# A change to a kernel

A Trainium2 kernel in raw Bass. Each change is traced through the code before it is run; then its result is given, and at the end why.

## The inputs

From the reference program:

~~~python
kernel_name = 'mk_decoder_preln_d4_seqx_r8_af9fd2'
~~~

The reference program's inputs, by name, type and shape:

~~~text
x: float32 [4, 256, 128]
ctx_768: float32 [4, 1601, 96]
mask_BxS_bf1: bool [4, 256]
mask_BxS2_bf1: bool [4, 1601]
L0_attn_Wq: float32 [128, 128]
L0_attn_Wk: float32 [128, 128]
L0_attn_Wv: float32 [128, 128]
L0_attn_Wo: float32 [128, 128]
L0_attn_ln_g: float32 [128]
L0_attn_ln_b: float32 [128]
L0_attn_head_scales: float32 [8]
L0_attn_head_dirs: float32 [8, 3]
L0_xattn_Wq: float32 [128, 1024]
L0_xattn_Wk: float32 [96, 1024]
L0_xattn_Wv: float32 [96, 1024]
L0_xattn_Wout: float32 [1024, 128]
L0_xattn_bout: float32 [128]
L0_ffn_w1: float32 [512, 128]
L0_ffn_b1: float32 [512]
L0_ffn_w2: float32 [128, 512]
L0_ffn_b2: float32 [128]
L1_attn_W_qkv: float32 [384, 128]
L1_attn_W_out: float32 [128, 128]
L1_xattn_Wq: float32 [128, 128]
L1_xattn_bq: float32 [128]
L1_xattn_Wk: float32 [96, 128]
L1_xattn_bk: float32 [128]
L1_xattn_Wv: float32 [96, 128]
L1_xattn_bv: float32 [128]
L1_xattn_Wo: float32 [128, 128]
L1_xattn_bo: float32 [128]
L1_ffn_gate_w: float32 [16, 128]
L1_ffn_w1: float32 [16, 128, 512]
L1_ffn_w2: float32 [16, 512, 128]
L2_attn_Wq1: float32 [128, 128]
L2_attn_Wq2: float32 [128, 128]
L2_attn_Wk1: float32 [128, 128]
L2_attn_Wk2: float32 [128, 128]
L2_attn_Wv: float32 [128, 256]
L2_attn_Wc: float32 [256, 128]
L2_attn_lq1: float32 [16, 8]
L2_attn_lk1: float32 [16, 8]
L2_attn_lq2: float32 [16, 8]
L2_attn_lk2: float32 [16, 8]
L2_xattn_Wq: float32 [128, 128]
L2_xattn_Wk: float32 [96, 128]
L2_xattn_Wv: float32 [96, 128]
L2_xattn_W_film_in: float32 [128, 256]
L2_xattn_b_film_in: float32 [256]
L2_xattn_W_film_out: float32 [128, 256]
L2_xattn_b_film_out: float32 [256]
L2_xattn_g_norm_in: float32 [128]
L2_xattn_b_norm_in: float32 [128]
L2_xattn_g_norm_out: float32 [128]
L2_xattn_b_norm_out: float32 [128]
L2_xattn_g_ffn: float32 [128]
L2_xattn_b_ffn: float32 [128]
L2_xattn_W1: float32 [128, 512]
L2_xattn_b1: float32 [512]
L2_xattn_W2: float32 [512, 128]
L2_xattn_b2: float32 [128]
L2_xattn_log_dt: float32 [128]
L2_xattn_A_re: float32 [128, 64]
L2_xattn_A_im: float32 [128, 64]
L2_xattn_C_re: float32 [128, 64]
L2_xattn_C_im: float32 [128, 64]
L2_xattn_D_skip: float32 [128]
L2_xattn_mod_gate: float32 []
L2_ffn_conv_w: float32 [128, 128, 3]
L2_ffn_conv_b: float32 [128]
L2_ffn_wqkv: float32 [384, 128]
L2_ffn_bqkv: float32 [384]
L2_ffn_wo: float32 [128, 128]
L2_ffn_bo: float32 [128]
L2_ffn_ln1_g: float32 [128]
L2_ffn_ln1_b: float32 [128]
L2_ffn_gate_w: float32 [128, 8]
L2_ffn_gate_b: float32 [8]
L2_ffn_w1: float32 [8, 128, 512]
L2_ffn_b1: float32 [8, 512]
L2_ffn_w2: float32 [8, 512, 128]
L2_ffn_b2: float32 [8, 128]
L2_ffn_ln2_g: float32 [128]
L2_ffn_ln2_b: float32 [128]
L3_attn_ln1_w: float32 [128]
L3_attn_ln1_b: float32 [128]
L3_attn_ln2_w: float32 [128]
L3_attn_ln2_b: float32 [128]
L3_attn_modr_w1: float32 [128, 32]
L3_attn_modr_b1: float32 [32]
L3_attn_modr_w2: float32 [32, 1]
L3_attn_modr_b2: float32 [1]
L3_attn_m_in_w: float32 [128, 512]
L3_attn_m_conv_w: float32 [256, 4]
L3_attn_m_conv_b: float32 [256]
L3_attn_m_xproj_w: float32 [256, 33]
L3_attn_m_out_w: float32 [256, 128]
L3_attn_moe_r_w: float32 [128, 8]
L3_attn_moe_r_b: float32 [8]
L3_attn_moe_w1: float32 [8, 128, 512]
L3_attn_moe_b1: float32 [8, 512]
L3_attn_moe_w2: float32 [8, 512, 128]
L3_attn_moe_b2: float32 [8, 128]
L3_xattn_W_d2v: float32 [128, 96]
L3_xattn_b_d2v: float32 [128]
L3_xattn_W_img: float32 [128, 128]
L3_xattn_b_img: float32 [128]
L3_xattn_W_txt: float32 [128, 128]
L3_xattn_b_txt: float32 [128]
L3_xattn_W_att0: float32 [64, 128]
L3_xattn_b_att0: float32 [64]
L3_xattn_W_att1: float32 [64, 128]
L3_xattn_b_att1: float32 [64]
L3_xattn_W_f1: float32 [512, 256]
L3_xattn_b_f1: float32 [512]
L3_xattn_W_f2: float32 [128, 512]
L3_xattn_b_f2: float32 [128]
L3_ffn_ln1_g: float32 [128]
L3_ffn_ln1_b: float32 [128]
L3_ffn_ln2_g: float32 [128]
L3_ffn_ln2_b: float32 [128]
L3_ffn_Wq: float32 [128, 128]
L3_ffn_bq: float32 [128]
L3_ffn_Wk: float32 [128, 128]
L3_ffn_bk: float32 [128]
L3_ffn_Wv: float32 [128, 128]
L3_ffn_bv: float32 [128]
L3_ffn_Wo: float32 [128, 128]
L3_ffn_bo: float32 [128]
L3_ffn_Wr: float32 [128, 8]
L3_ffn_br: float32 [8]
L3_ffn_e_w1: float32 [8, 128, 512]
L3_ffn_e_b1: float32 [8, 512]
L3_ffn_e_w2: float32 [8, 512, 128]
L3_ffn_e_b2: float32 [8, 128]
~~~

## The kernel

This version passes the check below. Parts that the changes do not touch are left out, as marked.

~~~python
from contextlib import ExitStack, contextmanager
import concourse.bass as bass
import numpy as np
from concourse import mybir
F32 = mybir.dt.float32
BF16 = mybir.dt.bfloat16
U8 = mybir.dt.uint8
I32 = mybir.dt.int32
ALU = mybir.AluOpType
ACT = mybir.ActivationFunctionType
X = mybir.AxisListType.X
RADD = bass.bass_isa.ReduceOp.add
RMAX = bass.bass_isa.ReduceOp.max
P = 128
B, S, C = 4, 256, 128
TILES = B * S // P
TPB = S // P
N = B * S
CTX, CD = 1601, 96
JT = (CTX + P - 1) // P
# ... lines 21 to 27 left out
        self.nc, self.ctx, self.dram = nc, ctx, dram
        self.turn = 0
        self.banks = [[ctx.enter_context(nc.semaphore(f"bank{b}_signal{i}")) for i in range(SIGNALS)]
                      for b in range(2)]
# ... lines 32 to 35 left out
        self.ident = self.sb("identity", [P, P])
        self.identb = self.sb("identity_bf16", [P, P], BF16)
        self.future = self.sb("future_keys", [P, P], BF16)
        self.keep = self.sb("past_or_present", [P, P])
# ... lines 40 to 50 left out
        self.ps = ctx.enter_context(nc.psum_tensor("banks", [P, 8, 512], F32))
    def sb(self, name, shape, dt=F32, ctx=None):
        return (ctx or self.ctx).enter_context(self.nc.sbuf_tensor(name, shape, dt))
# ... lines 54 to 73 left out
        self.engine, self.done, self.n = engine, done, 0
# ... lines 75 to 150 left out
def to_columns(k, src, dstT, gain=None, shift=None):
    with k.stage() as (block, signal):
        turned = signal()
        @block.tensor
        def _(pe):
            for t in range(TILES):
                pe.transpose(k.ps[:, t // 4, (t % 4) * P:(t % 4 + 1) * P], src[:, t, :], k.ident[:]).then_inc(turned, 1)
# ... lines 158 to 167 left out
def normalise_columns(k, src, rows, dstT, gain=None, shift=None, column_gain=None, column_shift=None, eps=1e-5, values=None):
    shared = ACT_TILES if gain is None else ()
    mine = [t for t in range(TILES) if t not in shared]
    with k.stage() as (block, signal):
# ... lines 172 to 177 left out
        def _(pe):
            for t in range(TILES):
# ... lines 180 to 183 left out
                pe.transpose(k.ps[:, t // 4, (t % 4) * P:(t % 4 + 1) * P], rows[:, t, :], k.ident[:]).then_inc(turned, 1)
# ... lines 185 to 296 left out
def self_attention(k, ctx_name, qT, kT, v, y, heads, dv, causal=True):
# ... lines 298 to 306 left out
    with ExitStack() as ctx:
# ... lines 308 to 311 left out
        rden = k.sb(ctx_name + "_reciprocal_sums", [P, TILES, heads], ctx=ctx)
        with k.stage() as (block, signal):
            scanned, reduced, turned, shifted, scored, exped, summed, copied, upright, recip, normed, cleared = (signal() for _ in range(12))
# ... lines 315 to 328 left out
            def _(pe):
                def scan(u):
                    if u:
                        pe.wait_ge(shifted, u)
# ... lines 333 to 346 left out
                def score(u):
                    pe.wait_ge(shifted, u + 1)
# ... lines 349 to 370 left out
                def values(u):
# ... lines 372 to 378 left out
                    mm.then_inc(summed, 1)
# ... lines 380 to 389 left out
                for t in range(TILES):
                    for g in range(groups):
                        mm = pe.transpose(k.ps[:, t, g * P:(g + 1) * P], yT[:, t, g, :], k.ident[:])
                    mm.then_inc(upright, 1)
            @block.scalar
            def _(act):
                for u, (b, g, segments) in enumerate(units):
                    act.wait_ge(scored, u + 1)
                    if u >= 2:
                        act.wait_ge(summed, u - 1)
                    act.activation(probs[:, u % 2], k.ps[:, 4:8, 0:width], ACT.Exp).then_inc(exped, 1)
                    act.wait_ge(summed, u + 1)
                    first, n = b * TPB + segments[0][0], len(segments)
                    act.copy(yT[:, first:first + n, g, :], k.ps[:, 4:4 + n, spare]).then_inc(copied, 1)
            @block.vector
            def _(dve):
                dve.memset(low[:], 0.0).then_inc(cleared, 1)
                dve.wait_ge(cleared, 1)
                for u, (b, g, segments) in enumerate(units):
# ... lines 409 to 418 left out
                    it = segments[0][0]
                    dve.tensor_tensor(qs[:, u % 2, 0:n * P].rearrange("p (s j) -> p s j", j=P),
                                      qT[:, g, b * S + it * P:b * S + (it + n) * P].rearrange("p (s j) -> p s j", j=P),
                                      k.ps[:, 0:n, spare], ALU.add).then_inc(shifted, 1)
                for t in range(TILES):
                    dve.wait_ge(upright, t + 1)
                    o = k.ps[:, t, 0:BOTH].rearrange("p (h e) -> p h e", e=32)
                    dve.reciprocal(rden[:, t, :], o[:, :, dv]).then_inc(recip, 1)
                    dve.wait_ge(recip, t + 1)
                    dve.tensor_tensor(y[:, t], o[:, :, 0:dv], rden[:, t, :, None].broadcast_to([P, heads, dv]), ALU.mult).then_inc(normed, 1)
# ... lines 429 to 445 left out
    return (pad_heads(np.tile(t, (1, 4)).astype(np.float32), d, 1).T for t in (cos, sin))
# ... lines 447 to 527 left out
    H, d, G = 8, 16, 2
# ... lines 529 to 559 left out
def rotated_columns(k, w, plain, q, kk, scale, values):
    G, HALF = plain.shape[1], 512
# ... lines 562 to 629 left out
def layer2_attention(k):
    H, d, G = 16, 8, 4
    LAMBDA = 0.8 - 0.6 * float(np.exp(-0.3))
    with ExitStack() as ctx:
# ... lines 634 to 650 left out
        with k.stage() as (block, signal):
            own, sums, exps, var_ready, sd_ready = (signal() for _ in range(5))
            @block.scalar
            def _(act):
                act.wait_ge(sums, 1)
# ... lines 656 to 659 left out
            def _(dve):
# ... lines 661 to 664 left out
                dve.tensor_reduce(ls[:, 0:2, :], lam[:, 0:2], X, ALU.add).then_inc(sums, 1)
# ... lines 666 to 694 left out
    both = [("T", i) for i in items] + [("rows", r) for r in rows]
# ... lines 696 to 752 left out
RING = 11
# ... lines 754 to 765 left out
def attend_all_places(k, c1, rows1, fold_q, fold_v, bufs):
    ring, top, folded_top, greatest, q1, first, yT, gap, recip = bufs
    with k.stage() as (block, signal):
        scored, copied, shifted, exped, summed = (signal() for _ in range(5))
        maxed, half_fold, joined, folded, placed = (signal() for _ in range(5))
        queried, query_placed, differed, weighed = (signal() for _ in range(4))
        evacuated, combined, totalled, divided, mixed, added = (signal() for _ in range(6))
        @block.tensor
        def _(pe):
# ... lines 775 to 791 left out
            def values(s):
# ... lines 793 to 800 left out
                mm.then_inc(summed, 1)
# ... lines 802 to 807 left out
            def mix(n):
                pe.wait_ge(divided, n + 1)
# ... lines 810 to 827 left out
        def _(act):
            def query(n):
# ... lines 830 to 832 left out
                act.copy(q1[:, n % 2, :], k.ps[0:CD, 7, :]).then_inc(query_placed, 1)
            def exponentials(s):
                js = GROUP[s][1]
                act.wait_ge(shifted, s + 1)
# ... lines 837 to 842 left out
            def take(s):
                js = GROUP[s][1]
                for p in range(2):
                    act.wait_ge(scored, 2 * s + p + 1)
                    if s >= RING:
                        act.wait_ge(summed, s - RING + 1)
                    pair = js[2 * p:2 * p + 2]
                    r = height(pair[-1])
                    act.copy(ring[0:r, s % RING, 2 * p:2 * p + len(pair), :], k.ps[0:r, 2 * p:2 * p + len(pair), :]).then_inc(copied, 1)
# ... lines 852 to 866 left out
        def _(dve):
            made = [0]
            behind = [0, 0]
            def shift(s):
# ... lines 871 to 879 left out
                ins.then_inc(shifted, 1)
            def maximum(s, p):
# ... lines 882 to 894 left out
                dve.tensor_tensor(o, before, ring[0:r, s % RING, 2 * p:2 * p + m, :], ALU.max).then_inc(maxed, 1)
# ... lines 896 to 909 left out
            def differ(n):
# ... lines 911 to 913 left out
                dve.tensor_tensor(gap[:], greatest[0:CW, 0, :], greatest[0:CW, 1, :], ALU.subtract).then_inc(differed, 1)
            def evacuate(n):
                dve.wait_ge(summed, LAST[2 * n] + 1)
                dve.wait_ge(weighed, n + 1)
                dve.tensor_tensor(first[:], k.ps[0:CW, 4, :], gap[:], ALU.mult).then_inc(evacuated, 1)
            def combine(n):
                dve.wait_ge(summed, LAST[2 * n + 1] + 1)
# ... lines 921 to 924 left out
            def divide(n):
                dve.wait_ge(totalled, n + 1)
                dve.reciprocal(recip[:], k.ps[:, 7, 0:4]).then_inc(divided, 1)
            def add(n):
                dve.wait_ge(mixed, n + 1)
                dve.wait_ge(divided, n + 1)
# ... lines 931 to 959 left out
        def _(pool):
            for u in range(UNITS):
                pool.wait_ge(folded, u + 1)
                if u >= 2:
                    pool.wait_ge(shifted, LAST[u - 2] + 1)
                    pool.wait_ge(differed, u // 2)
                pool.partition_all_reduce(greatest[:, u % 2, :], folded_top[:], P, RMAX).then_inc(placed, 1)
# ... lines 967 to 1014 left out
def layer0_context(k):
    with k.ahead, ExitStack() as ctx:
# ... lines 1017 to 1019 left out
        bufs = (k.sb("L0x_ring", [P, RING, 4, 512], ctx=ctx), k.sb("L0x_maxima", [P, 2, 2, 512], ctx=ctx),
# ... lines 1021 to 1038 left out
ITEMS = [(it, c, h) for it in range(TPB) for c in range(4) for h in range(4)]
# ... lines 1040 to 1063 left out
def attend_clipped(k, w, qT, context, c_sum, marks, limit, pick, y, arrived, bufs):
    d, H, G = 8, 16, 4
    k_rows, kT, v, probs, floor, mx, nm, low, qs, yT, rden = bufs
    U = len(X_UNITS)
    with k.stage() as (block, signal):
        scanned, reduced, gathered, clamped, turned, shifted = (signal() for _ in range(6))
        filled, taken, clipped, summed, copied, spread_keys, cleared = (signal() for _ in range(7))
        summed_context, upright, recip, normed = (signal() for _ in range(4))
# ... lines 1072 to 1094 left out
        def _(pe):
            def scan(m):
# ... lines 1097 to 1100 left out
                if burst == 0 and u:
                    pe.wait_ge(shifted, u)
                if m:
                    pe.wait_ge(reduced, m)
                for i, item in enumerate(BURSTS[burst]):
                    it, c, h = ITEMS[item]
# ... lines 1107 to 1114 left out
            def fill(slot):
# ... lines 1116 to 1126 left out
                elif kind == "floor":
                    pe.wait_ge(shifted, at + 1)
# ... lines 1129 to 1138 left out
            def values(p):
# ... lines 1140 to 1150 left out
                mm.then_inc(summed, 1)
# ... lines 1152 to 1173 left out
            for t in range(TILES):
                for g in range(G):
                    mm = pe.transpose(k.ps[:, t, g * P:(g + 1) * P], yT[:, t, g, :], k.ident[:])
                mm.then_inc(upright, 1)
        @block.scalar
        def _(act):
            def take(slot):
# ... lines 1181 to 1186 left out
                elif kind == "values":
                    if at == 1:
                        act.wait_ge(cleared, 4)
                    if at >= 2:
                        act.wait_ge(summed, PAIR[JT * G * (at - 1) - 1] + 1)
                    full = JT - 1
                    act.copy(v[:, at % 2, 0:full, :, 0:d], k.ps[:, 3:7, :].rearrange("p a (j h e) -> p (a j) h e", h=H, e=d)[:, 0:full])
                    act.copy(v[0:JLAST, at % 2, full, :, 0:d], k.ps[0:JLAST, 6, 0:P].rearrange("p (h e) -> p h e", h=H)).then_inc(taken, 1)
                elif kind == "floor":
                    if at >= 2:
                        act.wait_ge(clipped, JT * (at - 1))
                    act.activation(floor[:, at % 2, :].rearrange("p (h q) -> p h q", h=4), k.ps[:, 3:7, 0:S], ACT.Exp, bias=limit[:]).then_inc(taken, 1)
                else:
                    r, m = height(PAIRS[at][0] % JT), len(PAIRS[at])
                    if at >= 2:
                        act.wait_ge(summed, at - 1)
# ... lines 1203 to 1205 left out
            def copy(u):
                b, g = X_UNITS[u]
                act.wait_ge(summed, PAIR[JT * (u + 1) - 1] + 1)
                act.copy(yT[:, TPB * b:TPB * (b + 1), g, :], k.ps[:, 7, 0:S].rearrange("p (t j) -> p t j", t=TPB)).then_inc(copied, 1)
# ... lines 1210 to 1226 left out
        def _(dve):
# ... lines 1228 to 1239 left out
            def add(u):
                b, g = X_UNITS[u]
                dve.wait_ge(turned, u + 1)
                if u >= 2:
                    dve.wait_ge(taken, SLOT[("pair", PAIR[JT * (u - 1) - 1])] + 1)
                dve.tensor_tensor(qs[:, u % 2, :].rearrange("p (t j) -> p t j", t=TPB),
                                  qT[:, g, b * S:(b + 1) * S].rearrange("p (t j) -> p t j", t=TPB), k.ps[:, 0:TPB, 0:P], ALU.add).then_inc(shifted, 1)
# ... lines 1247 to 1274 left out
            for t in range(TILES):
                dve.wait_ge(upright, t + 1)
                o = k.ps[:, t, :].rearrange("p (h e) -> p h e", e=32)
                dve.reciprocal(rden[:, t, :], o[:, :, d]).then_inc(recip, 1)
                dve.wait_ge(recip, t + 1)
                dve.tensor_tensor(y[:, t], o[:, :, 0:d], rden[:, t, :, None].broadcast_to([P, H, d]), ALU.mult).then_inc(normed, 1)
def layer1_context(k):
    H, d, G = 16, 8, 4
    with ExitStack() as ctx:
# ... lines 1284 to 1303 left out
        bufs = (k.sb("L1x_k_rows", [P, CTX], ctx=ctx), kT, v, probs,
# ... lines 1305 to 1452 left out
def ternary_layers(k, w, qT, t1, t2, h, hq, small, square, s2):
    F = 4
    down = small[:, 4:8]
    with k.stage() as (block, signal):
        product, biased, active, squared, greatest, own, ms, root = (signal() for _ in range(8))
# ... lines 1458 to 1480 left out
        def _(act):
# ... lines 1482 to 1490 left out
            for t in range(0, TILES, 2):
                act.wait_ge(turned, t + 1)
                act.copy(columns(t), bank(t)).then_inc(by_act, 1)
        @block.vector
        def _(dve):
            step = Steps(dve, own)
            def magnitude(t):
                dve.wait_ge(active, t + 1)
                dve.tensor_reduce(down[:, 2, t:t + 1], h[:, t, :], X, ALU.max, apply_absolute_value=True).then_inc(greatest, 1)
# ... lines 1500 to 1509 left out
            dve.wait_ge(greatest, TILES)
# ... lines 1511 to 1541 left out
        lowered, exped, risen = signal(), signal(), signal()
# ... lines 1543 to 1558 left out
def linear_attention(k, qT, kT, v, y, blocks, heads, d, bufs):
    weights, yT, den, rden = bufs
# ... lines 1561 to 1564 left out
    with k.stage() as (block, signal):
        scored, masked, summed, copied, upright, floored, recip, normed = (signal() for _ in range(8))
# ... lines 1567 to 1569 left out
        def _(pe):
# ... lines 1571 to 1580 left out
            def values(u):
# ... lines 1582 to 1587 left out
                mm.then_inc(summed, 1)
# ... lines 1589 to 1594 left out
            for t in range(TILES):
                for g in range(groups):
                    mm = pe.transpose(k.ps[:, t, g * P:(g + 1) * P], yT[:, t, g, :], k.ident[:])
                mm.then_inc(upright, 1)
        @block.scalar
        def _(act):
            for u, (b, g) in enumerate(units):
                act.wait_ge(summed, u + 1)
                act.copy(yT[:, b * TPB:(b + 1) * TPB, g, :], k.ps[:, 4 * (u % 2):4 * (u % 2) + TPB, spare]).then_inc(copied, 1)
        @block.vector
        def _(dve):
            for u, (b, g) in enumerate(units):
                dve.wait_ge(scored, u + 1)
                if u >= 2:
                    dve.wait_ge(summed, u - 1)
                dve.tensor_tensor(weights[:, u % 2], k.ps[:, 4 * (u % 2):4 * (u % 2) + 4, 0:3 * P],
                                  blocks[:, None, :].broadcast_to([P, 4, 3 * P]), ALU.mult).then_inc(masked, 1)
            for t in range(TILES):
                dve.wait_ge(upright, t + 1)
# ... lines 1614 to 1616 left out
                dve.reciprocal(rden[:, t, :], den[:, t, :]).then_inc(recip, 1)
                dve.wait_ge(recip, t + 1)
                dve.tensor_tensor(y[:, t], o[:, :, 0:d], rden[:, t, :, None].broadcast_to([P, heads, d]), ALU.mult).then_inc(normed, 1)
def layer1_attention(k):
    H, d, G = 16, 8, 4
    with ExitStack() as ctx:
# ... lines 1623 to 1629 left out
        bufs = (k.sb("L1a_weights", [P, 2, 4, 3 * P], ctx=ctx), k.sb("L1a_y_columns", [P, TILES, G, P], ctx=ctx),
# ... lines 1631 to 1747 left out
class ImageAhead:
    NAMES = ("d2v", "img", "txt", "att0", "att1", "f1", "f2")
    def __init__(self, k):
        self.k, self.ctx = k, ExitStack()
# ... lines 1752 to 1762 left out
        self.big = k.sb("L3x_big", [P, B * CTX], ctx=self.ctx)
        self.ints = k.sb("L3x_integers", [P, B * CTX], BF16, ctx=self.ctx)
        self.greatest = k.sb("L3x_greatest", [P, 3, B], ctx=self.ctx)
        self.s = [k.sb(f"L3x_scales_{q}", [P, 2], ctx=self.ctx) for q in range(3)]
        self.joint = k.sb("L3x_joint", [P, 7], ctx=self.ctx)
        self.sums = k.sb("L3x_sums_of_image", [P, B, len(CHUNKS)], ctx=self.ctx)
        self.avg = k.sb("L3x_mean_image", [P, B], ctx=self.ctx)
        with k.stage() as (block, signal):
            @block.sync
            def _(sp):
                sp.dma_start(self.big[0:CD, :].rearrange("c (b n) -> c b n", b=B), k.dram["context"].rearrange("b c n -> c b n")).then_inc(self.here, 16)
# ... lines 1774 to 1779 left out
    def part(self, q, b):
        rows = CD if q == 0 else P
        return self.big[0:rows, b * CTX:(b + 1) * CTX], self.ints[0:rows, b * CTX:(b + 1) * CTX]
class ImageWork:
    def __init__(self, a):
        self.a = a
    def begin(self, signal):
        self.found, self.local, self.whole, self.scaled = signal(), signal(), signal(), signal()
        self.divided, self.rounded, self.product, self.taken = signal(), signal(), signal(), signal()
        self.own, self.measured, self.weighed, self.halved = signal(), signal(), signal(), signal()
        self.done = {s: 0 for s in ("found", "local", "whole", "divided", "rounded")}
    def absolute(self, dve, q, b):
        dve.tensor_reduce(self.a.greatest[0:CD if q == 0 else P, q, b:b + 1], self.a.part(q, b)[0], X, ALU.max,
                          apply_absolute_value=True).then_inc(self.found, 1)
        self.done["found"] += 1
    def combine(self, dve, q):
        dve.wait_ge(self.found, self.done["found"])
        dve.tensor_reduce(self.a.s[q][:, 1:2], self.a.greatest[:, q, :], X, ALU.max).then_inc(self.local, 1)
# ... lines 1798 to 1805 left out
    def divide(self, act, q, b):
        big = self.a.part(q, b)[0]
        act.activation(big, big, ACT.Copy, scale=self.a.s[q][0:big.shape[0], 1:2]).then_inc(self.divided, 1)
    def settle(self, dve, q, b):
        big, ints = self.a.part(q, b)
        dve.tensor_scalar(ints, big, MAGIC, MAGIC, ALU.add, ALU.subtract).then_inc(self.rounded, 1)
# ... lines 1812 to 1817 left out
    def take(self, act, q, b, c, n):
        at, m = CHUNKS[c]
        act.wait_ge(self.product, n + 1)
        act.activation(self.a.big[:, b * CTX + at:b * CTX + at + m], self.a.k.ps[:, 6 + n % 2, 0:m], ACT.Identity,
                       bias=self.a.w["b_img" if q else "b_d2v"], scale=self.a.joint[:, q:q + 1],
                       accum_out=self.a.sums[:, b, c:c + 1] if q else None).then_inc(self.taken, 1)
# ... lines 1824 to 1828 left out
class ImageFirst(ImageWork):
# ... lines 1830 to 1856 left out
    def vector(self, dve):
# ... lines 1858 to 1883 left out
        for b in range(2):
            dve.wait_ge(self.divided, b + 1)
# ... lines 1886 to 1889 left out
        for b in range(2, 4):
            dve.wait_ge(self.divided, b + 1)
# ... lines 1892 to 1910 left out
        for b in range(2):
            dve.wait_ge(self.divided, B + b + 1)
            self.settle(dve, 1, b)
        yield
        for b in range(2, 4):
            dve.wait_ge(self.divided, B + b + 1)
# ... lines 1917 to 1925 left out
class ImageLast(ImageWork):
# ... lines 1927 to 1943 left out
    def vector(self, dve):
# ... lines 1945 to 1954 left out
        step(dve.tensor_reduce(a.avg[:], a.sums[:], X, ALU.add))
# ... lines 1956 to 1961 left out
        for b in range(2):
            dve.wait_ge(self.divided, b + 1)
            self.settle(dve, 2, b)
        yield
        for b in range(2, 4):
            dve.wait_ge(self.divided, b + 1)
# ... lines 1968 to 1976 left out
def gate_bias(k, name, gates, b2, acc, E):
    with ExitStack() as ctx:
        gT = k.sb(name + "_gates_turned", [E, N], ctx=ctx)
        with k.stage() as (block, signal):
            turned = signal()
            @block.tensor
            def _(pe):
                for t in range(TILES):
                    pe.transpose(k.ps[0:E, t // 4, (t % 4) * P:(t % 4 + 1) * P], gates[:, t, :], k.ident[:]).then_inc(turned, 1)
# ... lines 1986 to 1994 left out
def layer1_ffn(k):
# ... lines 1996 to 2000 left out
    with ExitStack() as ctx:
# ... lines 2002 to 2022 left out
        def number(dve, step):
            dve.memset(zeros[:], 0.0)
            dve.tensor_copy(keepb[:], k.keep[:])
# ... lines 2026 to 2033 left out
        with k.stage() as (block, signal):
# ... lines 2035 to 2037 left out
            def _(act):
                act.copy(zb[:, 0], k.z[:]).then_inc(cut, 1)
# ... lines 2040 to 2077 left out
def run_slots(k, E, capacity, PIECES, experts_ahead, bufs):
    ew, here = experts_ahead.w, experts_ahead.here
    numbers, own_slot, slot, gate, into, back, slot_row, xs, hT, ys, rest, zeros, zb = bufs
    with k.stage() as (block, signal):
        rowed, row_here, put, filled, taken, hidden, activated, product, kept, backed, own, gathered, cut = (signal() for _ in range(13))
# ... lines 2083 to 2088 left out
        def _(pe):
# ... lines 2090 to 2106 left out
            def second(e):
                pe.wait_ge(activated, e + 1)
                if e >= 2:
                    pe.wait_ge(kept, e - 1)
# ... lines 2111 to 2113 left out
            def gather(e):
                pe.wait_ge(kept, e + 1)
# ... lines 2116 to 2125 left out
            for t in range(TILES):
                mm = pe.transpose(k.ps[0:capacity, 3 + t // 4, t % 4 * P:(t % 4 + 1) * P], slot[:, t:t + 1].broadcast_to([P, capacity]), k.ident[:])
# ... lines 2128 to 2140 left out
        def _(act):
            def take(n):
                c, m = PIECES[n]
                act.wait_ge(filled, n + 1)
                act.copy(xs[:, c:c + m], k.ps[:, n, 0:m]).then_inc(taken, 1)
# ... lines 2146 to 2156 left out
        def _(dve):
# ... lines 2158 to 2163 left out
            def keep(e):
                bank = k.ps[0:capacity, (7, 0)[e % 2], 0:P]
                dve.wait_ge(product, e + 1)
                step(dve.tensor_copy(ys[:, e, 0, :], bank))
                step(dve.tensor_tensor(rest[:, e % 2, 0, :], bank, ys[:, e, 0, :], ALU.subtract))
                step(dve.tensor_copy(ys[:, e, 1, :], rest[:, e % 2, 0, :]))
                step(dve.tensor_tensor(rest[:, e % 2, 1, :], rest[:, e % 2, 0, :], ys[:, e, 1, :], ALU.subtract))
                dve.tensor_copy(ys[:, e, 2, :], rest[:, e % 2, 1, :]).then_inc(kept, 1)
            for e in range(E):
                dve.tensor_scalar(back[:, e, :], slot_row[:], own_slot[0:capacity, e:e + 1], None, ALU.is_equal).then_inc(backed, 1)
            for e in range(E):
                keep(e)
# ... lines 2176 to 2181 left out
def padded_bias(b, d, groups, last=0.0):
    out = pad_heads(b[None], d, groups).reshape(groups, P).T.copy()
# ... lines 2184 to 2261 left out
    ready, exped = act_sems
# ... lines 2263 to 2269 left out
def layer2_ffn(k):
    H, d, G, E = 16, 8, 4, 8
    k.image_ahead = image = ImageAhead(k)
    with ExitStack() as ctx:
# ... lines 2274 to 2280 left out
        with ExitStack() as inner:
            zp = k.sb("L2f_padded", [P, B, S + 2], ctx=inner)
            q = k.sb("L2f_q", [P, G, N], ctx=inner)
            kk = k.sb("L2f_k", [P, G, N], ctx=inner)
            v = k.sb("L2f_v", [P, TILES, H, 32], ctx=inner)
# ... lines 2286 to 2341 left out
def layer3_ffn(k):
    H, d, G, E = 16, 8, 4, 8
    with ExitStack() as ctx:
# ... lines 2345 to 2348 left out
        kept = k.sb("L3f_kept", [P, TILES, E], ctx=ctx)
# ... lines 2350 to 2353 left out
        with ExitStack() as inner:
            q = k.sb("L3f_q", [P, G, N], ctx=inner)
            kk = k.sb("L3f_k", [P, G, N], ctx=inner)
            v = k.sb("L3f_v", [P, TILES, H, 32], ctx=inner)
            y = k.sb("L3f_y", [P, TILES, H, d], ctx=inner)
# ... lines 2359 to 2368 left out
        with k.stage() as (block, signal):
# ... lines 2370 to 2379 left out
            def _(dve):
# ... lines 2381 to 2384 left out
                step(dve.tensor_tensor(kept[:], gates[:], top[:, :, 1:2].broadcast_to(wide), ALU.is_ge))
                dve.tensor_tensor(gates[:], gates[:], top[:, :, 0:1].broadcast_to(wide), ALU.subtract).then_inc(ready, 1)
                dve.wait_ge(exped, 1)
                step(dve.tensor_tensor(gates[:], gates[:], kept[:], ALU.mult))
# ... lines 2389 to 2395 left out
def layer3_attention(k):
    E = 8
    CAP = S // 2
    with ExitStack() as ctx:
# ... lines 2400 to 2408 left out
        before = k.sb("L3a_before", [P, TPB, S], ctx=ctx)
        strict = k.sb("L3a_strictly_before", [P, P], ctx=ctx)
        rank, chosen, at, weight = (k.sb("L3a_" + n, [P, TILES], ctx=ctx) for n in ("rank", "chosen", "position", "weight"))
        tmp = k.sb("L3a_compare", [P, 2, S], ctx=ctx)
# ... lines 2413 to 2422 left out
        def order(dve, step):
            dve.tensor_scalar(places[:], k.count[:, 0:E], -1.0, E + 1.0, ALU.mult, ALU.add)
            dve.tensor_tensor(strict[:], k.keep[:], k.ident[:], ALU.subtract)
            for it in range(TPB):
                for jt in range(TPB):
                    o = before[:, it, jt * P:(jt + 1) * P]
                    if jt == it:
                        dve.tensor_scalar(o, k.keep[:], -1.0, 1.0, ALU.mult, ALU.add)
                    else:
                        dve.memset(o, float(jt < it))
        linear_rows(k, [(hrT, w["w2"])], copy_product(s, w["b2"]), 1, order)
        everywhere(k, s[:].rearrange("p t o -> p (t o)"), wide, sB)
        with k.stage() as (block, signal):
            own = signal()
            @block.vector
            def _(dve):
                step = Steps(dve, own)
                for t in range(TILES):
                    row = sB[:, (t // TPB) * S:(t // TPB + 1) * S]
                    step(dve.scalar_tensor_tensor(out=tmp[:, 0], in0=row, scalar=s[:, t, :], in1=before[:, t % TPB, :],
                                                  op0=ALU.is_equal, op1=ALU.mult))
                    step(dve.scalar_tensor_tensor(out=tmp[:, 1], in0=row, scalar=s[:, t, :], in1=tmp[:, 0],
                                                  op0=ALU.is_gt, op1=ALU.add))
                    step(dve.tensor_reduce(rank[:, t:t + 1], tmp[:, 1], X, ALU.add))
                step(dve.tensor_scalar(chosen[:], rank[:], CAP - 0.5, None, ALU.is_lt))
        everywhere(k, rank[:], wide, rB)
        with k.stage() as (block, signal):
# ... lines 2450 to 2462 left out
            def _(dve):
# ... lines 2464 to 2476 left out
                for t in range(TILES):
                    step(dve.scalar_tensor_tensor(out=tmp[:, 0], in0=r4[:, t // TPB], scalar=at[:, t:t + 1], in1=s4[:, t // TPB],
                                                  op0=ALU.is_equal, op1=ALU.mult))
                    step(dve.tensor_reduce(weight[:, t:t + 1], tmp[:, 0], X, ALU.add))
# ... lines 2481 to 2590 left out
PLACES_UNITS = [(b, it, h) for b in range(B) for it in range(TPB) for h in range(PLACES_H)]
# ... lines 2592 to 2597 left out
def best_places(k, w, ct, c_all, hidden, scaled):
    H = PLACES_H
    units = PLACES_UNITS
    with ExitStack() as ctx:
# ... lines 2602 to 2604 left out
        v = k.sb("L2x_v", [P, 2, JT, P], ctx=ctx)
# ... lines 2606 to 2616 left out
        with k.stage() as (block, signal):
# ... lines 2618 to 2628 left out
            def _(act):
                for h in range(1, H, 2):
                    act.wait_ge(cleared, h + 1)
                    act.copy(qh[32 * h:32 * h + 32, h, :], q[32 * h:32 * h + 32, 0, :])
        project_context(k, [(w["k"], c_all[:, 0, :], kT[:, 0], None)],
                        [(c_all[:, 0, :], w["v"], lambda copy, j, rows, product: copy(v[0:rows, 0, j, :], product))])
        with k.stage() as (block, signal):
            scored, copied, topped, exped, left, weighed, taken, recip, turned, moved, summed, stored = (signal() for _ in range(12))
# ... lines 2637 to 2640 left out
            def _(pe):
                def turn_and_sum(g):
                    pe.wait_ge(taken, H * (g + 1))
                    for i in range(4):
# ... lines 2645 to 2647 left out
                        for j in range(4 * i, min(4 * i + 4, JT)):
                            mm = pe.transpose(k.ps[0:height(j), 4 + i % 2, (j % 4) * P:(j % 4 + 1) * P],
                                              mixed[:, g % 2, j * P:j * P + height(j)], k.ident[:])
# ... lines 2651 to 2654 left out
                def add(g, i):
# ... lines 2656 to 2658 left out
                    for j in range(4 * i, min(4 * i + 4, JT)):
                        mm = pe.matmul(k.ps[:, 6, 0:P], pT[0:height(j), i % 2, (j % 4) * P:(j % 4 + 1) * P],
                                       v[0:height(j), g // TPB % 2, j, :], start=j == 0, stop=j == JT - 1)
                    mm.then_inc(summed, 1)
                def project(job):
# ... lines 2664 to 2670 left out
                    else:
                        for j in range(4 * i, min(4 * i + 4, JT)):
# ... lines 2673 to 2675 left out
                for n, (b, it, h) in enumerate(units):
# ... lines 2677 to 2680 left out
                    for i, (c, m) in enumerate(CHUNKS):
                        pe.matmul(k.ps[:, i, 0:m], k.onesb[0:1, :], hidden[:, b * CTX + c:b * CTX + c + m], start=True, stop=False)
                        mm = pe.matmul(k.ps[:, i, 0:m], qh[:, h, b * S + it * P:b * S + (it + 1) * P], kT[:, b % 2, c:c + m],
# ... lines 2684 to 2691 left out
            def _(act):
                def copy(n):
                    act.wait_ge(scored, n + 1)
                    if n >= 2:
                        act.wait_ge(topped, n - 1)
                        act.wait_ge(exped, n - 1)
                    act.copy(sc[:, n % 2, :], k.ps[:, 0:4, :].rearrange("p a n -> p (a n)")[:, 0:CTX]).then_inc(copied, 1)
                def place(job):
                    b, what, i = job
                    act.wait_ge(projected, PLACES_JOBS.index(job) + 1)
                    if what == "k":
                        c, m = CHUNKS[i]
                        act.copy(kT[:, b % 2, c:c + m], k.ps[:, 7, 0:m]).then_inc(placed, 1)
                    else:
                        if b >= 2:
                            act.wait_ge(summed, 4 * TPB * (b - 1))
                        m, r = (4, P) if i < 3 else (1, JLAST)
                        act.copy(v[0:r, b % 2, 4 * i:4 * i + m, :], k.ps[0:r, 7, 0:m * P].rearrange("p (j n) -> p j n", j=m)).then_inc(placed, 1)
                def move(g):
                    for i in range(4):
                        n = 4 * g + i
                        act.wait_ge(turned, n + 1)
                        if n >= 2:
                            act.wait_ge(summed, n - 1)
                        r, c = (P, 512) if i < 3 else (JLAST, P)
                        act.copy(pT[0:r, i % 2, 0:c], k.ps[0:r, 4 + i % 2, 0:c]).then_inc(moved, 1)
# ... lines 2718 to 2723 left out
                copy(0)
                for job in places_jobs(0):
                    place(job)
                for n in range(len(units)):
                    if n + 1 < len(units):
                        copy(n + 1)
# ... lines 2730 to 2745 left out
            def _(pool):
                for n, (b, it, h) in enumerate(units[:-1]):
# ... lines 2748 to 2760 left out
            def _(dve):
# ... lines 2762 to 2767 left out
                def store(g):
                    dve.wait_ge(summed, 4 * (g + 1))
# ... lines 2770 to 2817 left out
def filter_spectrum(k, w, spectrum, c_all, hidden, mask, tiles):
    full = [P, P, LOW]
    with ExitStack() as ctx:
# ... lines 2821 to 2829 left out
        with k.stage() as (block, signal):
            here, masks, own, constants, rates, multiples = (signal() for _ in range(6))
            bent, sined, exped, kept, absolute = (signal() for _ in range(5))
# ... lines 2833 to 2840 left out
            def _(act):
# ... lines 2842 to 2864 left out
                act.wait_ge(kept, 1)
                multiply(angle, th, LOW).then_inc(multiples, 1)
                act.wait_ge(kept, 2)
# ... lines 2868 to 2873 left out
            def _(dve):
# ... lines 2875 to 2927 left out
                dve.sem_inc(kept, 1)
# ... lines 2929 to 2932 left out
                dve.tensor_tensor(U[:], U[:], ev[:], ALU.mult).then_inc(kept, 1)
# ... lines 2934 to 2961 left out
def steer(k, w, mask, ct, z0, xin, film, shift):
    with ExitStack() as ctx:
        cT = k.sb("L2x_steer_columns", [P, N], ctx=ctx)
        with k.stage() as (block, signal):
# ... lines 2966 to 2968 left out
            def _(pe):
                pe.wait_ge(masked, 1)
                for t in range(TILES):
                    pe.transpose(k.ps[:, t // 4, t % 4 * P:(t % 4 + 1) * P], ct[:, t, :], k.ident[:]).then_inc(turned, 1)
# ... lines 2973 to 2984 left out
            def _(act):
                for half in range(2):
                    act.wait_ge(turned, 4 * (half + 1))
                    act.copy(cT[:, half * 512:(half + 1) * 512], k.ps[:, half, :]).then_inc(moved, 1)
# ... lines 2989 to 3022 left out
def filter_long(k, w, spectrum, xin, z0, film, shift, xt):
# ... lines 3024 to 3027 left out
    with ExitStack() as ctx:
        ys = k.sb("L2x_products", [P, 2, 2, B, P], ctx=ctx)
        tmp = k.sb("L2x_tmp", [P, 2, B, P], ctx=ctx)
        with k.stage() as (block, signal):
# ... lines 3032 to 3052 left out
            def _(dve):
# ... lines 3054 to 3057 left out
                for f in range(2):
# ... lines 3059 to 3064 left out
                    step.start(dve.tensor_tensor(tmp[:, 0], imag, ks, ALU.mult))
                    step.start(dve.tensor_tensor(ys[:, 1, f], real, ks, ALU.mult))
                    step.start(dve.tensor_tensor(tmp[:, 1], imag, kc, ALU.mult))
                    step.settle()
                    step.start(dve.tensor_tensor(ys[:, 0, f], ys[:, 0, f], tmp[:, 0], ALU.subtract))
                    step(dve.tensor_tensor(ys[:, 1, f], ys[:, 1, f], tmp[:, 1], ALU.add))
# ... lines 3071 to 3094 left out
def layer2_context(k):
    with ExitStack() as ctx:
# ... lines 3097 to 3106 left out
        with ExitStack() as inner:
            film = k.sb("L2x_film", [P, 2, TILES, 2 * P], ctx=inner)
            shift = k.sb("L2x_film_shift", [P, 2, 2 * P], ctx=inner)
# ... lines 3110 to 3112 left out
        with ExitStack() as inner:
            h = k.sb("L2x_hidden", [P, 4, N], ctx=inner)
# ... lines 3115 to 3165 left out
def project_image(k, ints, attn, joint, biases, rows, keys, v):
    units = [(i, b) for i in range(2) for b in range(B)]
    with k.stage() as (block, signal):
        filled, kept, seen, taken = signal(), signal(), signal(), signal()
        @block.tensor
        def _(pe):
            for n, (i, b) in enumerate(units):
                for half in range(2):
                    if n:
                        pe.wait_ge(kept, 2 * n - 1 + half)
# ... lines 3176 to 3178 left out
                for half in range(2):
                    if n >= 2:
                        pe.wait_ge(taken, 2 * n - 3 + half)
                    for j in range(8 * half, min(8 * half + 8, JT)):
# ... lines 3183 to 3187 left out
        def _(act):
            for n, (i, b) in enumerate(units):
                for half in range(2):
                    act.wait_ge(filled, 2 * n + half + 1)
                    c, m = 1024 * half, min(1024, CTX - 1024 * half)
                    act.activation(keys[:, i, b, c:c + m], k.ps[:, 2 * half:2 * half + 2, :].rearrange("p a n -> p (a n)")[:, 0:m],
                                   ACT.Identity, bias=biases[i], scale=joint[:, 2 + i:3 + i]).then_inc(kept, 1)
        @block.vector
        def _(dve):
            for n, (i, b) in enumerate(units):
                for half in range(2):
                    dve.wait_ge(seen, 2 * n + half + 1)
                    o = k.ps[:, 4 + 2 * (n % 2) + half, :].rearrange("p (j e) -> p j e", e=64)
                    for r, at, m in ((P, 0, 8),) if half == 0 else ((P, 0, JT - 9), (JLAST, JT - 9, 1)):
                        ins = dve.scalar_tensor_tensor(out=v[0:r, i, b, 8 * half + at:8 * half + at + m, 0:64], in0=o[0:r, at:at + m, :],
                                                       scalar=joint[0:r, 2 + i:3 + i], in1=rows[i][0:r, None, :].broadcast_to([r, m, 64]),
                                                       op0=ALU.mult, op1=ALU.add)
# ... lines 3205 to 3211 stand in the diff
    G = len(groups)
    def lies(i):
        return 2 * (i % 2) + i // 2
    def part(b, g):
# ... lines 3216 to 3222 stand in the diff
                n = G * b + g
                if n >= 2:
                    pe.wait_ge(copied, n - 1)
                for i, j in enumerate(groups[g]):
                    r, t = min(P, CTX - j * P), slice(64 * (i % 2), 64 * (i % 2) + 64)
                    mm = pe.matmul(k.ps[0:r, 2 * (n % 2) + i % 2, (i // 2) * S:(i // 2 + 1) * S], keys[t, b, j * P:j * P + r],
                                   q1[t, b * S:(b + 1) * S], start=True, stop=True)
                    if i == len(groups[g]) - 2:
                        mm.then_inc(scored, 1)
# ... lines 3232 to 3250 stand in the diff
                if b == 0:
                    pe.wait_ge(heard, 1)
                for g in range(G):
                    score(b, g)
            pe.wait_ge(heard, 2)
            for b in range(B):
                for g in range(G):
# ... lines 3258 to 3266 stand in the diff
                act.wait_ge(asked, half + 1)
                act.mul(q1[:, half * 512:(half + 1) * 512], k.ps[:, 4 + half, :], P ** -0.5).then_inc(heard, 1)
            def take(b, g):
                n = G * b + g
                act.wait_ge(scored, 2 * n + 2)
                if b >= 3:
                    act.wait_ge(summed, G * (b - 3) + g + 1)
                o = part(b, g)
                r, m = o.shape[0], len(groups[g])
                act.copy(o.rearrange("p a n -> p (a n)"),
                         k.ps[0:r, 2 * (n % 2):2 * (n % 2) + 2, :].rearrange("p a n -> p (a n)")[:, 0:m * S]).then_inc(copied, 1)
            def exponentials(b, g):
# ... lines 3279 to 3289 stand in the diff
            ask(1)
            for g in range(G):
                take(1, g)
            for b in range(B):
                for g in range(G):
# ... lines 3295 to 3301 stand in the diff
                if b:
                    dve.wait_ge(folded, b)
                dve.wait_ge(copied, G * b + 2)
                dve.tensor_tensor(top, part(b, 0), part(b, 1), ALU.max).then_inc(maxed, 1)
                dve.wait_ge(copied, G * b + 3)
                dve.wait_ge(maxed, 3 * b + 1)
                dve.tensor_tensor(top, top, part(b, 2), ALU.max).then_inc(maxed, 1)
                dve.wait_ge(copied, G * b + 4)
                dve.wait_ge(maxed, 3 * b + 2)
                dve.tensor_tensor(top[0:JLAST, 0, :], top[0:JLAST, 0, :], part(b, 3)[:, 0, :], ALU.max).then_inc(maxed, 1)
                dve.wait_ge(maxed, 3 * b + 3)
                dve.tensor_tensor(half_top, top[:, 0:2, :], top[:, 2:4, :], ALU.max).then_inc(half_folded, 1)
                dve.wait_ge(half_folded, b + 1)
                if b:
                    dve.wait_ge(placed, b)
                dve.tensor_tensor(folded_top[:], half_top[:, 0, :], half_top[:, 1, :], ALU.max).then_inc(folded, 1)
            def shift(b):
                dve.wait_ge(placed, b + 1)
                for g in range(G):
# ... lines 3321 to 3328 stand in the diff
                dve.wait_ge(inverted, b + 1)
                if b:
                    dve.wait_ge(fused_in, b)
                dve.tensor_tensor(tmp[:], o[:, :, 0:d], rden[:, :, None].broadcast_to([P, TPB, d]), ALU.mult).then_inc(divided, 1)
                dve.wait_ge(divided, b + 1)
                for it in range(TPB):
                    f = fused[:, b * TPB + it, :].rearrange("p (a n) -> p a n", a=2)
                    ins = dve.scalar_tensor_tensor(out=f, in0=tmp[:, it, None, :].broadcast_to([P, 2, d]), scalar=0.1, in1=f,
                                                   op0=ALU.mult, op1=ALU.add)
                ins.then_inc(fused_in, 1)
# ... lines 3339 to 3348 left out
        def _(pool):
            for b in range(B):
                pool.wait_ge(folded, b + 1)
                if b >= 2:
                    pool.wait_ge(shifted, G * (b - 1))
                pool.partition_all_reduce(greatest[:, b % 2, :], folded_top[:], P, RMAX).then_inc(placed, 1)
def layer3_context(k):
    a = k.image_ahead
    with a.ctx, ExitStack() as ctx:
        w, tern, scales, joint, avg, ints = a.w, a.tern, a.scales, a.joint, a.avg, a.ints
        fused = k.sb("L3x_fused", [P, TILES, P], ctx=ctx)
        s_ = k.sb("L3x_scales", [P, 3], ctx=ctx)
        with ExitStack() as inner:
            qz = k.sb("L3x_text_integers", [P, N], BF16, ctx=inner)
            halves = k.sb("L3x_both_halves", [P, P], ctx=inner)
            keys = k.sb("L3x_k", [P, 2, B, CTX], ctx=inner)
# ... lines 3365 to 3371 stand in the diff
                def _(dve):
                    dve.memset(v[:, :, :, :, 64:65], 1.0)
                    for n in range(2):
                        dve.tensor_tensor(halves[:, n * 64:(n + 1) * 64], k.ident[:, 0:64], k.ident[:, 64:P], ALU.add)
            project_image(k, ints[:], [tern["att0"], tern["att1"]], joint, [w["b_att0"], w["b_att1"]], [w["r_att0"], w["r_att1"]], keys, v)
            normalise_columns(k, k.x, k.z, k.zT)
            quantise(k, [(k.zT[:], qz[:])], s_)
            joint_scale(k, joint[:, 4:5], scales["txt"], s_)
            def write_fused(dve, step, t, product):
                dve.scalar_tensor_tensor(out=fused[:, t, :], in0=product, scalar=joint[:, 4:5], in1=w["b_txt"], op0=ALU.mult, op1=ALU.add)
            linear_rows(k, [(qz, tern["txt"][:])], write_fused, P)
            for i in range(2):
                to_columns(k, fused, k.zT)
                attend_image(k, halves, k.zT, keys[:, i], v[:, i], fused, bufs)
        with ExitStack() as inner:
            cat = k.sb("L3x_joined", [P, 2, N], BF16, ctx=inner)
            qa = k.sb("L3x_mean_integers", [P, B], ctx=inner)
            h = k.sb("L3x_hidden", [P, 4, N], ctx=inner)
            hq = k.sb("L3x_hidden_integers", [P, 4, N], BF16, ctx=inner)
# ... lines 3391 to 3482 left out
~~~

## The check

Each version is built for the chip and then run in the instruction-level simulator with its race detector on. The run must end, and the outputs must be finite and agree with the reference within bounds. A version can fail by a data race, a semaphore race, a deadlock, NaN or inf, wrong values, a read of memory that it has not written, or a refusal by the build. The simulator fills memory that was never written with NaN and refuses most reads of bytes that still belong to an earlier tile.

## Change 1, to the kernel above

~~~diff
--- before.py
+++ after.py
@@ -3205,7 +3205,7 @@
                     ins.then_inc(taken, 1)
 def attend_image(k, halves, qT, keys, v, fused, bufs):
     d = 64
-    q1, ring, big, folded_top, greatest, sums, rden, tmp = bufs
+    q1, ring, big, folded_top, greatest, rden, tmp = bufs
     third, top, half_top = (big[:, at * S:(at + m) * S].rearrange("p (a n) -> p a n", n=S) for at, m in ((0, JT), (JT, 4), (JT + 4, 2)))
     ring = [ring[:, 0], ring[:, 1], third]
     groups = [range(j, min(j + 4, JT)) for j in range(0, JT, 4)]
@@ -3216,7 +3216,7 @@
         return ring[b % 3][0:P if len(groups[g]) == 4 else JLAST, 4 * g:4 * g + len(groups[g]), :]
     with k.stage() as (block, signal):
         asked, heard, scored, copied, maxed, half_folded, folded, placed = (signal() for _ in range(8))
-        shifted, exped, summed, kept, upright, inverted, divided, fused_in = (signal() for _ in range(8))
+        shifted, exped, summed, inverted, divided, fused_in = (signal() for _ in range(6))
         @block.tensor
         def _(pe):
             def score(b, g):
@@ -3232,19 +3232,14 @@
                 mm.then_inc(scored, 1 if len(groups[g]) > 1 else 2)
             def add(b, g):
                 pe.wait_ge(exped, G * b + g + 1)
-                if g == 0 and b:
-                    pe.wait_ge(kept, b)
+                if g == 0 and b >= 2:
+                    pe.wait_ge(divided, b - 1)
                 for i, j in enumerate(groups[g]):
                     r = min(P, CTX - j * P)
-                    mm = pe.matmul(k.ps[0:d + 1, 6, 0:S], v[0:r, b, j, :], ring[b % 3][0:r, 4 * g + lies(i), :], start=j == 0, stop=j == JT - 1)
+                    for it in range(TPB):
+                        mm = pe.matmul(k.ps[:, 6 - 2 * (b % 2) + it, 0:d + 1], ring[b % 3][0:r, 4 * g + lies(i), it * P:(it + 1) * P],
+                                       v[0:r, b, j, :], start=j == 0, stop=j == JT - 1)
                 mm.then_inc(summed, 1)
-            def set_upright(b):
-                pe.wait_ge(kept, b + 1)
-                if b:
-                    pe.wait_ge(divided, b)
-                for it in range(TPB):
-                    mm = pe.transpose(k.ps[:, 7, it * P:it * P + d + 1], sums[:, it * P:(it + 1) * P], k.ident[0:d + 1, 0:d + 1])
-                mm.then_inc(upright, 1)
             for half in range(2):
                 pe.matmul(k.ps[:, 4 + half, :], halves[:], qT[:, half * 512:(half + 1) * 512], start=True, stop=True).then_inc(asked, 1)
             for b in range(2):
@@ -3258,9 +3253,6 @@
                     if b + 2 < B:
                         score(b + 2, g)
                     add(b, g)
-                    if g == 1 and b:
-                        set_upright(b - 1)
-            set_upright(B - 1)
         @block.scalar
         def _(act):
             def ask(half):
@@ -3279,11 +3271,6 @@
                 act.wait_ge(shifted, G * b + g + 1)
                 o = part(b, g)
                 act.activation(o, o, ACT.Exp).then_inc(exped, 1)
-            def keep(b):
-                act.wait_ge(summed, G * (b + 1))
-                if b:
-                    act.wait_ge(upright, b)
-                act.copy(sums[:], k.ps[0:d + 1, 6, 0:S]).then_inc(kept, 1)
             ask(0)
             for g in range(G):
                 take(0, g)
@@ -3295,7 +3282,6 @@
                     exponentials(b, g)
                     if b + 2 < B:
                         take(b + 2, g)
-                keep(b)
         @block.vector
         def _(dve):
             def maximum(b):
@@ -3321,8 +3307,8 @@
                     o = part(b, g)
                     dve.tensor_tensor(o, o, greatest[0:o.shape[0], b % 2, None, :].broadcast_to(list(o.shape)), ALU.subtract).then_inc(shifted, 1)
             def finish(b):
-                dve.wait_ge(upright, b + 1)
-                o = k.ps[:, 7, 0:TPB * P].rearrange("p (a n) -> p a n", a=TPB)
+                dve.wait_ge(summed, G * (b + 1))
+                o = k.ps[:, 6 - 2 * (b % 2):8 - 2 * (b % 2), 0:d + 1]
                 if b:
                     dve.wait_ge(divided, b)
                 dve.reciprocal(rden[:], o[:, :, d]).then_inc(inverted, 1)
@@ -3365,7 +3351,7 @@
             v = k.sb("L3x_v", [P, 2, B, JT, 65], ctx=inner)
             bufs = (k.sb("L3x_q", [P, N], ctx=inner), k.sb("L3x_ring", [P, 2, JT, S], ctx=inner), a.big,
                     k.sb("L3x_folded_top", [P, S], ctx=inner), k.sb("L3x_greatest_score", [P, 2, S], ctx=inner),
-                    k.sb("L3x_sums", [65, S], ctx=inner), k.sb("L3x_reciprocal", [P, TPB], ctx=inner),
+                    k.sb("L3x_reciprocal", [P, TPB], ctx=inner),
                     k.sb("L3x_tmp", [P, TPB, 64], ctx=inner))
             with k.stage() as (block, signal):
                 @block.vector
~~~

### Trace

1. The hunks in order.
- `attend_image` unpacks seven buffers, without `sums`.
- The second `signal()` line makes six signals: `kept` and `upright` go, the rest stay.
- `add` on PE swaps operands. The stationary operand is a 128-column slice of the ring, the moving one is `v[0:r, b, j, :]`, and the output is `k.ps[:, 6 - 2 * (b % 2) + it, 0:d + 1]`. The wait on `kept` becomes a wait on `divided` for b >= 2.
- `set_upright` and its two call sites go.
- `keep` on the scalar engine and its call go.
- `finish` waits on `summed` and reads two banks.
- The `bufs` tuple in `layer3_context` drops `L3x_sums`.

2. Names and arity. The unpack takes q1, ring, big, folded_top, greatest, rden, tmp. The tuple gives L3x_q, L3x_ring, a.big, L3x_folded_top, L3x_greatest_score, L3x_reciprocal, L3x_tmp. That is seven against seven in the same order. The printed uses of `sums`, `kept` and `upright` in this function are all deleted. SBUF use falls by one [65, 256] fp32 buffer.

3. Shapes of the new matmul. TPB = 256/128 = 2, JT = 13, and JLAST = 1601 - 12*128 = 65. For j = 0, r = 128: the stationary operand is ring[0:128, slot, it*128:(it+1)*128], so K = 128 and M = 128. The moving operand is v[0:128, b, 0, :] with 65 columns, and the output is [128, 65]. For j = 12, r = 65: both operands have 65 partitions and the output is still [128, 65]. All operands start at partition 0, both inputs are in SBUF in fp32, and 65 fp32 columns take 260 bytes of one 2 KiB bank. The shapes are legal.

4. Is the same product computed? The old output was v.T @ ring: row e, column query. The new one is ring.T @ v: row query within tile `it`, column e. The old transpose put query on partitions and e on columns as well, so `finish` receives the same layout. The slot is `4 * g + lies(i)`. Score i goes to bank i%2, half i//2, and `take` flattens the two banks, giving 2*(i%2) + i//2, which is `lies(i)`. For i = 0..3 this gives 0, 2, 1, 3, all within the group. The last group has only i = 0, slot 12. The values match.

5. Could the two accumulation groups clear each other? For each j the loop runs it = 0, then it = 1, and both have start=True at j = 0. With b even the banks are 6 and 7; with b odd they are 4 and 5. The Trainium skill's PSUM page says a first matmul clears written bits over its whole bank and the quadrants it writes. Two groups open together would break in one bank, but here each `it` owns a bank. `start=j == 0` clears stale bits of each bank, and j = 1..12 add over the same 128 partitions and 65 columns. This holds.

6. Who used the banks before? Scores use `2 * (n % 2) + i % 2`, banks 0 to 3. The asks write `4 + half`, banks 4 and 5, and the scalar engine reads them in `act.mul(q1[...], k.ps[:, 4 + half, :], ...)` with an increment of `heard`. Can add(1, 0) overwrite banks 4 and 5 before that read? PE runs `pe.wait_ge(heard, 2)` before the main loop over b, so both reads are finished. Banks 6 and 7 have no earlier user printed inside the stage.

7. Reuse of the output banks.
- b = 0 writes 6, 7 with no extra wait.
- b = 1 writes 4, 5, closed by `heard`.
- b = 2 writes 6, 7 after `divided` >= 1. Increment 1 sits on finish(0)'s `tensor_tensor`, which reads `o`. The reciprocal, the other reader, precedes it through `dve.wait_ge(inverted, b + 1)`.
- b = 3 writes 4, 5 after `divided` >= 2, covering finish(1).
The wait sits at g = 0, ahead of every matmul of that b on the same queue.

8. Can a read meet a PE write in one bank? finish(0) reads `k.ps[:, 6:8, 0:65]` after `summed` >= 4, while PE may be in add(1, g) on banks 4, 5 or in scores on banks 0 to 3. finish(1) reads 4:6 while PE may be in add(2, g) on 6, 7. finish(3) reads 4:6 after `summed` >= 16, the last add. The scalar engine reads only banks 0 to 3 once the asks are done. No bank is shared in time.

9. Does `summed` mean the whole sum? `mm.then_inc(summed, 1)` hangs on the last matmul of the group: the last i with it = 1. The tensor-engine page states that matmuls complete in program order, so the it = 0 matmul is finished too. There are four groups per b, so G*(b+1) gives 4, 8, 12, 16. Only PE increments it, in order.

10. Waits lost with `keep` and `set_upright`. The deleted `act.wait_ge(summed, G * (b + 1))` may have protected the ring. `take(3, g)` overwrites ring[0] and has its own wait `summed` >= g + 1, which covers add(0, g). take(2, g) fills the third slot, not used by b = 0 or 1. There is no other reuse with B = 4. DVE's own reads of part(0, g) were in maximum and shift; the scalar engine waited on `shifted` for that part before take(3, g). The ring stays ordered.

11. Can the new PE wait close a cycle? The DVE call order lies in left-out lines. add(2, 0) needs finish(0), which needs `summed` >= 4, already issued by PE. What DVE may run ahead of finish(0) is maximum or shift. maximum(3) needs take(3, g), which needs score(3, g), issued by PE at b = 1 just before add(1, g), and `summed` >= g + 1 from b = 0. shift(2) and shift(3) need pool results from those maxima and no add of b = 2. The pool's own waits are on `folded` and, for b >= 2, on `shifted`. add(3, 0) needs finish(1), which needs `summed` >= 8, already past, plus `fused_in` >= 1 from DVE itself. No printed wait of these functions leads back to add(2) or add(3) from finish(0) or finish(1).

12. `finish` operands. For b odd the slice is 4:6, for b even 6:8, shape [128, 2, 65]. `o[:, :, d]` is [128, 2], matching `rden` [P, TPB]. `o[:, :, 0:d]` is [128, 2, 64], matching `tmp`. The multiply has one PSUM input and one SBUF input, as the PSUM page requires. `rden` is rewritten after `divided` >= b and `tmp` after `fused_in` >= b. Every element read is written: column 64 comes from the memset ones in `v`, columns 0 to 63 from `project_image`, with 65 rows in the last chunk.

13. Weighing. No fault has been found. The riskiest new access is add(2, 0) writing bank 6 while finish(0) could still read it, closed by `pe.wait_ge(divided, b - 1)`; next is add(1, 0) on the ask banks, closed by `pe.wait_ge(heard, 2)`. The unseen DVE order leaves a small residue. The forecast is a pass.

Verdict before the run: it passes the check (chance of passing: 95 in 100).

### Result

The version passed the check. It also gave the right result on a Trainium2 chip.

## Why change 1 passed

A near version failed with a data race:

~~~text
PsumBankConflict: PSUM bank conflict (core 0): DVE READ(banks) and the earlier PE WRITE(banks) both use PSUM bank 6, partitions 0-31, and nothing orders them: the earlier instruction is PE instruction #10525 and engine DVE is only synchronized with PE instructions through #10524.
Prior Instruction I-27901 :  PE Matmult wait:S[bank0_signal9]>=8 out=[dt.float32@banks_set+3200:[[4096, 128], [1, 65]]] in=[dt.float32@L3x_v_set+1625:[[6760, 65], [1, 65]], dt.float32@L3x_ring_set+6400:[[6656, 65], [1, 128]]] start_tensor_calc=False stop_tensor_calc=True tile_size=(128, 128) tile_position=(0, 0) 
[cut]
~~~

From that version to this one:

~~~diff
--- before.py
+++ after.py
@@ -3238,5 +3238,5 @@
                     r = min(P, CTX - j * P)
                     for it in range(TPB):
-                        mm = pe.matmul(k.ps[:, 6 + it, b % 2 * P:b % 2 * P + d + 1], ring[b % 3][0:r, 4 * g + lies(i), it * P:(it + 1) * P],
+                        mm = pe.matmul(k.ps[:, 6 - 2 * (b % 2) + it, 0:d + 1], ring[b % 3][0:r, 4 * g + lies(i), it * P:(it + 1) * P],
                                        v[0:r, b, j, :], start=j == 0, stop=j == JT - 1)
                 mm.then_inc(summed, 1)
@@ -3309,5 +3309,5 @@
             def finish(b):
                 dve.wait_ge(summed, G * (b + 1))
-                o = k.ps[:, 6:8, b % 2 * P:b % 2 * P + d + 1]
+                o = k.ps[:, 6 - 2 * (b % 2):8 - 2 * (b % 2), 0:d + 1]
                 if b:
                     dve.wait_ge(divided, b)
~~~

The easiest break is DVE reading the sums of one b while PE already accumulates the next. PE holds back only from b = 2, by `pe.wait_ge(divided, b - 1)`. So add(1, g) may run during finish(0). The write `k.ps[:, 6 - 2 * (b % 2) + it, 0:d + 1]` puts b = 1 in banks 4 and 5, and the read `k.ps[:, 6 - 2 * (b % 2):8 - 2 * (b % 2), 0:d + 1]` of b = 0 stays in 6 and 7.

The near version split b by columns: `k.ps[:, 6 + it, b % 2 * P:b % 2 * P + d + 1]`. Its message names a PE write at offset 3200 = 6*512 + 128, so bank 6 and b odd. L3x_v offset 1625 = 845 + 780 gives b = 1, j = 12. Ring offset 6400 = 3328 + 3072 gives slot 12 of `ring[1]`, it = 0. The wait value 8 fits `exped` at b = 1, g = 3. The DVE instruction is not printed; it is likely finish(0), which waits only for `summed` 4. finish(1) waits for 8, past that matmul.

The deciding rule is stated by the Trainium skill's PSUM page and by the message: two engines must be ordered per bank and quadrant, disjoint columns being no protection. The reuse of banks 6 and 7 at b = 2 is kept by `divided`.

The trace in hindsight. The forecast was right. Step 8 decided it, by pairing finish(0) on banks 6 and 7 with add(1, g) on 4 and 5; step 7 closed the reuse two trips later. Step 8 leaves out finish(2), which reads 6:8 while PE may be in add(3, g) on 4 and 5, so the same alternation covers it. Step 11 rested on a DVE call order in left-out lines; the pass settles for the simulator that no cycle arises, and the correct chip run agrees. Steps 6 and 9 hold on recount: `heard` 2 precedes every add, and `summed` reaches 4, 8, 12, 16.

To carry over. When a PSUM hand-over through a copy is replaced by a direct read of double-buffered sums, check that the two buffers lie in different banks, not just different columns, and that the reuse wait covers the reader two trips back.
